# A change to a kernel

A Trainium2 kernel in raw Bass. Each change is traced through the code before it is run; then its result is given, and at the end why.

## The inputs

From the reference program:

~~~python
kernel_name = 'mk_gnn_resnorm_d4_gnn_r8_89de73'
~~~

The reference program's inputs, by name, type and shape:

~~~text
x: float32 [12500, 64]
src: int32 [200000]
dst: int32 [200000]
edge_type_33: int32 [200000]
edge_weight1: float32 [200000, 1]
L0_gnn_relation_emb: float32 [32, 64]
L1_gnn_msg_W: float32 [2, 64, 129]
L1_gnn_msg_b: float32 [2, 64]
L1_gnn_gru_Wih: float32 [2, 192, 64]
L1_gnn_gru_bih: float32 [2, 192]
L1_gnn_gru_Whh: float32 [2, 192, 64]
L1_gnn_gru_bhh: float32 [2, 192]
L2_gnn_W1_l: float32 [64, 16]
L2_gnn_b1: float32 [16]
L2_gnn_W1_r: float32 [64, 16]
L2_gnn_W2_l: float32 [16, 64]
L2_gnn_b2: float32 [64]
L2_gnn_W2_r: float32 [16, 64]
L3_gnn_W1_l: float32 [128, 64]
L3_gnn_b1: float32 [128]
L3_gnn_W1_r: float32 [128, 64]
L3_gnn_W2_l: float32 [64, 128]
L3_gnn_b2: float32 [64]
L3_gnn_W2_r: float32 [64, 128]
~~~

## The kernel

This version passes the check below. Parts that the changes do not touch are left out, as marked.

~~~python
import concourse.bass as bass
from concourse import mybir
from contextlib import ExitStack
FP32 = mybir.dt.float32
BF16 = mybir.dt.bfloat16
I32 = mybir.dt.int32
I16 = mybir.dt.int16
ALU = mybir.AluOpType
ACT = mybir.ActivationFunctionType
AX = mybir.AxisListType
P = 128
D = 64
N = 12500
NB = -(-N // P)
LAST = N - (NB - 1) * P
E = 200000
EP, EC = 125, E // 125
R = 32
G = 32
QG = G // 4
HG = G // 2
# ... lines 22 to 24 left out
GROUPS = 52
TILES = GROUPS * G
assert TILES >= E // P + NB and GROUPS % 2 == 0
ITERS = GROUPS // 2
assert (ITERS - 1) % UNROLL == 0
W = D + 2
TW = 104
C_EE, C_NE, C_IN, C_A, C_PP, C_OM, C_IO, C_KC = range(96, TW)
RW = D + 3
CH = 5
# ... lines 35 to 40 stand in the diff
LC = 2 * KB
LNC = NB // LC
MIN_NORM = 1e-15
MAX_NORM = 1.0 - 0.004
ARTANH_MAX = 1.0 - 1e-7
# ... lines 46 to 50 left out
def build(nc, a, out):
    ctx = ExitStack()
    with ctx:
        def sb(name, shape, dt=FP32):
            return ctx.enter_context(nc.sbuf_tensor(name, shape, dt))
        def sem(name):
            return ctx.enter_context(nc.semaphore(name))
# ... lines 58 to 60 left out
        rel_rows = nc.dram_tensor("rel_rows", (GROUPS, P, G * RW), FP32, kind="Internal").ap()
        head_hots = nc.dram_tensor("head_hots", (2 * GROUPS, P, HG * P), FP32, kind="Internal").ap()
# ... lines 63 to 68 left out
        rows = sb("rows", [P, 2, G, TW])
        onehot = sb("onehot", [P, 2, G, P])
        head0 = sb("head0", [P, G, TW])
        rel0 = sb("rel0", [P, G, RW])
        msg = sb("msg", [P, G, D])
        type_hot = sb("type_hot", [P, 2, G, R])
        sel_t = sb("sel_t", [P, 2, 4 * P])
        pay = sb("pay", [P, 2, G, 4], I32)
        sc = sb("sc", [P, SLOTS, G])
        blocks = sb("blocks", [1, TILES], I16)
        firsts = sb("firsts", [1, 2 * GROUPS], I16)
# ... lines 80 to 82 left out
        ident = sb("ident", [P, P])
        before = sb("before", [P, P], BF16)
# ... lines 85 to 90 left out
        head = [head0[:, :, :], flat_x[:, 0:G * TW].rearrange("p (t c) -> p t c", c=TW)]
        rel = [rel0[:, :, :], flat_x[:, G * TW:G * (TW + RW)].rearrange("p (t c) -> p t c", c=RW)]
# ... lines 93 to 106 left out
        flat_rows = rows[:, :, :, :].rearrange("p a b c -> p (a b c)")
        big = flat_rows[:, 0:NB * D].rearrange("p (b d) -> p b d", d=D)
        y = tab[:, :, :].rearrange("p a b -> p (a b)")[:, 0:NB * D].rearrange("p (b d) -> p b d", d=D)
        flat_hot = onehot[:, :, :, :].rearrange("p a b c -> p (a b c)")
        hist = flat_hot.bitcast(BF16)[0:EP, 0:2 * HC * NB].rearrange("p (h c b) -> p h c b", h=2, b=NB)
        flat_tab = tab[:, :, :].rearrange("p a b -> p (a b)")
        edges_in = acc[:, :, :].rearrange("p a b -> p (a b)").bitcast(I32)[0:EP, 0:4 * EC].rearrange("p (k c) -> p k c", k=4)
        later = flat_hot.bitcast(BF16)[0:EP, 2 * HC * NB:4 * HC * NB].rearrange("p (h c b) -> p h c b", h=2, b=NB)
        stage = flat_rows.bitcast(I32)[:, 0:2 * HC * 4].rearrange("p (h c k) -> p h c k", h=2, k=4)
        keyf = [flat_rows.bitcast(BF16)[0:EP, 800 + EC * k:800 + EC * k + EC] for k in range(2)]
        addr = flat_rows.bitcast(I32)[:, 2100:2100 + 2 * HC].rearrange("p (h c) -> p h c", h=2)
        posf = flat_rows[0:EP, 2200:2200 + HC]
        posi = flat_rows.bitcast(I32)[0:EP, 2250:2250 + 4 * HC].rearrange("p (k c) -> p k c", k=4)
        picked = flat_rows[0:EP, 2500:2500 + CH * NB].rearrange("p (c b) -> p c b", b=NB)
        start_f = flat_rows[:, 3000:3000 + CH * NB].rearrange("p (c b) -> p c b", b=NB)
        count_f = flat_rows[:, 3500:3500 + CH * NB].rearrange("p (c b) -> p c b", b=NB)
# ... lines 123 to 129 left out
        tile_cmp = flat_rows[:, 4900:4900 + TPP * NB].rearrange("p (t b) -> p t b", b=NB)
        flat_msg = msg[:, :, :].rearrange("p a b -> p (a b)")
        fill = flat_msg.bitcast(I32)[:, 0:G * 4].rearrange("p (t k) -> p t k", k=4)
        rel_sq = flat_msg[:, 512:512 + 4 * D].rearrange("p (a b) -> p a b", b=D)
        early = head0[:, :, :].rearrange("p t c -> p (t c)")
# ... lines 135 to 140 stand in the diff
            v = hot[:, at[0]:at[0] + KB * width].rearrange("p (b c) -> p b c", c=width)
            at[0] += KB * width
            return v
        st_us, st_xs = [part(P), part(P)], [part(D + 3), part(D + 3)]
        st_uTs, st_xTs, st_g = [part(P), part(P)], [part(P), part(P)], part(256)
        st_hTs = st_xTs
        st_o = flat_msg[:, 0:KB * D].rearrange("p (b c) -> p b c", c=D)
        hot_half = [flat_msg[:, 0:HG * P], flat_hot[:, 5900:5900 + HG * P]]
        HB = NB // 2
        sq_early = flat_hot[:, 4000:4000 + HB * D].rearrange("p (b d) -> p b d", d=D)
        q_in = flat_hot[:, 4000:4000 + KB * P].rearrange("p (b c) -> p b c", c=P)
        q_turned = flat_hot[:, 5000:5000 + KB * P].rearrange("p (b c) -> p b c", c=P)
        pair = [ctx.enter_context(nc.psum_tensor(f"pair{i}", [P, 1024], FP32)) for i in range(4)]
        bank = [pair[i // 2][:, 512 * (i % 2):512 * (i % 2) + 512] for i in range(8)]
        ps_sel, ps_head = (bank[0], bank[2]), bank[3]
        ps_types, ps_rel = bank[0], (bank[3], bank[0])
        ps_iota = bank[1][:, 0:P]
        ps_mix = bank[1][:, P:2 * P].rearrange("p (k t) -> p k t", k=4)
        ps_weight = bank[0][:, 0:NB]
        ps_half = [p[:, :] for p in pair[2:4]]
# ... lines 161 to 166 stand in the diff
        loads = sem("loads")
        consts_here = sem("consts_here")
        src_here = sem("src_here")
        fill_here = sem("fill_here")
# ... lines 171 to 176 stand in the diff
        S = {}
        for k in range(2):
            for n in ("hist_counted", "count_hot", "start_ready", "ranked", "rank_read", "staged", "hot_ready", "key_hot", "degree_read"):
                S[n, k] = sem(f"{n}_{k}")
            S["sent", k] = [sem(f"sent_{k}_{h}") for h in range(2)]
            for n in ("norms_asked", "norms_done", "q_staged", "q_transposed", "q_copied", "q_made", "q_kept"):
                S[n, k] = sem(f"{n}_{k}")
        loaded = [sem(f"loaded_{h}") for h in range(2)]
        rel_moved = [sem(f"rel_moved_{h}") for h in range(2)]
        hot_moved = [[sem(f"hot_moved_{h}_{u}") for u in range(2)] for h in range(2)]
        transposed, sel_copied = sem("transposed"), sem("sel_copied")
        TURNS = GROUPS * QG
        types_made, types_turned, types_kept, rel_made, rel_kept = (
            sem(x) for x in ("types_made", "types_turned", "types_kept", "rel_made", "rel_kept"))
        hot_made, rows_free, accumulated, scattered = (sem(x) for x in ("hot_made", "rows_free", "accumulated", "scattered"))
        LOADED, HOT, FREE, ADDED, SUMMED = ITERS * 16, GROUPS * 2, GROUPS + 2, GROUPS * 2 + 2, GROUPS * 2
        for n in range(PASSES):
            S["gathered", n] = [sem(f"gathered_{n}_{h}") for h in range(2)]
            if n < 2:
                for m in ("fetched", "fetch_copied", "asked", "answered", "coefficients", "mixed"):
                    S[m, n] = sem(f"{m}_{n}")
        for n in range(3):
            for m in ("blk_staged", "blk_transposed", "blk_copied", "blk_made", "blk_act", "blk_act2", "blk_back"):
                S[m, n + 10] = sem(f"{m}_{n}")
        blk_mid, blk_mid_kept, weights_made, weights_kept = (sem(x) for x in ("blk_mid", "blk_mid_kept", "weights_made", "weights_kept"))
        normed, centred, squared = (sem(x) for x in ("normed", "centred", "squared"))
        block = ctx.enter_context(nc.Block())
        EPB = 5
        def over(v, w):
            return v.unsqueeze(2).to_broadcast([v.shape[0], v.shape[1], w])
# ... lines 207 to 209 left out
        def await_reg(eng, who, s, v):
            eng.wait_ge(s, v)
            eng.sem_inc(tick[who], 1)
        def half(u):
            return slice(HG * u, HG * u + HG)
        def chunk(c):
            return slice(LC * c, LC * c + LC)
        pv = [p.rearrange("(g q t) k -> g q t k", q=P, t=G) for p in payload]
# ... lines 218 to 232 left out
        def _(sp):
            sp.dma_start(edges_in[:, 0, :], a["src"]).then_inc(src_here, 16)
# ... lines 235 to 237 left out
            for k, name in ((1, "dst"), (2, "edge_type_33")):
                sp.dma_start(edges_in[:, k, :], a[name]).then_inc(edges_here, 16)
            sp.dma_start(edges_in[:, 3, :].bitcast(FP32), a["edge_weight1"]).then_inc(edges_here, 16)
            sp.wait_ge(fill_here, 16)
            with sp.Fori(0, GROUPS) as g:
                for k in range(2):
                    sp.dma_start(pv[k][bass.ds(g, 1)].rearrange("a q t k -> (a q) t k"), fill).then_inc(filled, 16)
# ... lines 245 to 262 left out
            def load_pay(k, i, h):
                sp.dma_start(pay[:, h, :, :],
                             pv[k][bass.ds(2 * i + h, 1)].rearrange("a q t k -> (a q) t k")).then_inc(loaded[h], 16)
            def load_rel(i, h):
                sp.dma_start(rel[h].rearrange("p t c -> p (t c)"),
                             rel_rows[bass.ds(2 * i + h, 1)].rearrange("a q c -> (a q) c")).then_inc(rel_moved[h], 16)
            def store_rel(i, h):
                await_reg(sp, "sp", rel_kept, 2 * QG * i + (QG * h + QG))
                sp.dma_start(rel_rows[bass.ds(2 * i + h, 1)].rearrange("a q c -> (a q) c"),
                             rel[h].rearrange("p t c -> p (t c)")).then_inc(rel_moved[h], 16)
            def store_hot(i, h, u):
                await_reg(sp, "sp", types_made, 6 * i + (3 * h + u + 2))
                sp.dma_start(head_hots[bass.ds(4 * i + (2 * h + u), 1)].rearrange("a q c -> (a q) c"), hot_half[u]).then_inc(hot_moved[h][u], 16)
            def load_hot(m, i, h, u, free):
                if free:
                    await_reg(sp, "sp", scattered, 4 * i + (m * SUMMED + 2 * h + u - 3))
                sp.dma_start(onehot[:, h, half(u), :].rearrange("p t n -> p (t n)"),
                             head_hots[bass.ds(4 * i + (2 * h + u), 1)].rearrange("a q c -> (a q) c")).then_inc(hot_moved[h][u], 16)
            def types_pair(i, free):
                for h in range(2):
                    if free:
                        await_reg(sp, "sp", types_made, 6 * i + 3 * (h - 1))
                    load_pay(0, i, h)
                for h in range(2):
                    for u in range(2):
# ... lines 288 to 308 stand in the diff
                            load_rel(i, h)
                            for u in range(2):
                                load_hot(m, i, h, u, True)
                sp.wait_ge(loaded[1], (m + 2) * LOADED)
                sp.wait_ge(loaded[0], (m + 2) * LOADED)
# ... lines 314 to 319 left out
            def store_steps(dst, srcv, s, before_):
                nonlocal stored
                v = dst.rearrange("(b p) c -> p b c", p=P)
                with sp.Fori(0, NITERS) as i:
                    await_reg(sp, "sp", s, i + (before_ + 1))
                    sp.dma_start(v[:, bass.ds(i * KB, KB), :], srcv[:, bass.ds(i * KB, KB), :]).then_inc(stores, 16)
# ... lines 326 to 336 left out
            for h in range(2):
                sp.wait_ge(S["sent", 0][h], GITERS * HC * 16)
            types_pair(0, False)
            with sp.Fori(1, NITERS + 2) as i:
                types_pair(i, True)
            sp.wait_ge(S["q_kept", 0], NITERS)
            store_table(table_hyp, tab[:, :, :])
            with sp.Fori(NITERS + 2, ITERS) as i:
                types_pair(i, True)
            for h in range(2):
                sp.wait_ge(rel_moved[h], LOADED)
# ... lines 348 to 357 stand in the diff
            for t in range(2):
                sp.dma_start(w_cnt[0:D, t, D + 1:D + 2], a["msg_b"][t]).then_inc(x_again, 16)
                sp.dma_start(w_cnt[0:D, t, D + 2:D + 3], a["msg_We"][t]).then_inc(x_again, 16)
                sp.dma_start(w_msg[:, t, :], a["msg_Wx"][t]).then_inc(x_again, 16)
                sp.dma_start(w_ih[0:D, t, :], a["WihT"][t]).then_inc(x_again, 16)
# ... lines 363 to 369 left out
                sp.dma_start(w_c2[0:h, l, 0:D], a[names[2]]).then_inc(x_again, 16)
                sp.dma_start(w_c2[0:h, l, D:P], a[names[3]]).then_inc(x_again, 16)
                sp.dma_start(b_c1[0:h, l:l + 1], a[names[4]]).then_inc(x_again, 16)
            sp.dma_start(b_c2[:, 0, :], a["L2_gnn_b2"].partition_broadcast(P)).then_inc(x_again, 16)
            sp.dma_start(b_c2[:, 1, :], a["L3_gnn_b2"].partition_broadcast(P)).then_inc(x_again, 16)
# ... lines 375 to 392 stand in the diff
                    for c in range(LNC):
                        sp.wait_ge(normed, 3 * LNC + (c + 1))
                        whole = LC * c + LC if c + 1 < LNC else NB - 1
                        sp.dma_start(out[LC * c * P:whole * P, :].rearrange("(b p) d -> p b d", p=P), xs[:, LC * c:whole, :]).then_inc(stores, 16)
# ... lines 397 to 401 left out
        def _(pool):
            pool.wait_ge(filled, 2 * GROUPS * 16)
            for k in range(2):
                sent = S["sent", k]
                with pool.Fori(0, GITERS) as i:
                    for h in range(2):
                        await_reg(pool, "pool", S["staged", k], 2 * i + (h + 1))
                        for c in range(HC):
                            pool.indirect_dma_start(
                                out=payload[k][:, :], out_offset=bass.IndirectOffsetOnAxis(ap=addr[:, h, c:c + 1], axis=0),
                                in_=stage[:, h, c, :], in_offset=None,
                                bounds_check=TILES * P - 1, oob_is_err=False).then_inc(sent[h], 16)
            for k in range(2):
                for h in range(2):
                    pool.wait_ge(S["sent", k][h], GITERS * HC * 16)
            meet(pool, BN["prep0"])
            def gather(m, i, h):
                table, width = (table_hyp, TW) if m < 2 else (table_lin, D)
                await_reg(pool, "pool", loaded[h], 16 * i + ((m + 1) * LOADED + 16))
                await_reg(pool, "pool", rows_free, 2 * i + (m * FREE + h + 1))
                for t in range(G):
                    pool.indirect_dma_start(
                        out=rows[:, h, t, 0:width], out_offset=None, in_=table[:, :],
                        in_offset=bass.IndirectOffsetOnAxis(ap=pay[:, h, t, 0:1], axis=0)).then_inc(S["gathered", m][h], 16)
            def mix(m, g, h):
                for u in range(2):
# ... lines 428 to 430 left out
                    nc.gpsimd.tensor_tensor(rl, rl, over(EO[:, 3, half(u)], D), ALU.mult).then_inc(S["mixed", m], 1)
            def run_pass(m):
                if m < 2:
                    gather(m, 0, 0)
                    gather(m, 0, 1)
                    with pool.Fori(0, ITERS - 1) as i:
# ... lines 437 to 439 left out
                    mix(m, GROUPS - 2, 0)
                    mix(m, GROUPS - 1, 1)
                else:
                    with pool.Fori(0, ITERS) as i:
                        for h in range(2):
                            gather(m, i, h)
                for h in range(2):
                    pool.wait_ge(S["gathered", m][h], ITERS * G * 16)
# ... lines 448 to 462 left out
        def _(pe):
            def count(k, hot_, h, first):
                for c in range(NCH):
                    last = nc.tensor.matmul(ps_total[k][:, 0:CH * NB], ones_bf[0:EP, :],
                                            hot_[:, h, c * CH:c * CH + CH, :].rearrange("p c b -> p (c b)"),
                                            start=first and c == 0, stop=False, skip_group_check=True)
                last.then_inc(S["hist_counted", k], 1)
# ... lines 470 to 474 left out
            def rank(k, i, h):
                await_reg(pe, "pe", S["hot_ready", k], 2 * i + (h + 1))
                for c in range(NCH):
                    hot_c = hist[:, h, c * CH:c * CH + CH, :].rearrange("p c b -> p (c b)")
                    nc.tensor.matmul(place[0:EP, 0:CH * NB], before[0:EP, 0:EP], hot_c,
                                     start=False, stop=False, skip_group_check=True).then_inc(S["ranked", k], 1)
# ... lines 481 to 483 left out
            def degrees(k, i, h, first):
                await_reg(pe, "pe", S["key_hot", k], 2 * i + (h + 1))
                for c in range(HC):
                    last = nc.tensor.matmul(ps_degree[k], key_hot[:, c, :], hist[:, h, c, :],
                                            start=first and c == 0, stop=False, skip_group_check=True)
                last.then_inc(S["degree_read", k], 1)
            def q_step(i):
                one, two, made = ps_q[0]
                await_reg(pe, "pe", S["q_staged", 0], i + 1)
                for j in range(KB):
                    last = nc.tensor.transpose((one, two)[j // 4][0:D, (j % 4) * P:(j % 4) * P + P], q_in[:, j, 0:D], ident[:, :])
                last.then_inc(S["q_transposed", 0], 1)
                await_reg(pe, "pe", S["q_copied", 0], i + 1)
                for j in range(KB):
                    last = nc.tensor.matmul(made[:, j * R:j * R + R], q_turned[0:D, j, :], relT[:, :], start=True, stop=True)
                last.then_inc(S["q_made", 0], 1)
            def make_q():
                one, two, made = ps_q[1]
                def turn_rows(step, after):
                    if after:
                        pe.wait_ge(S["q_copied", 1], step)
                    for j in range(KB):
                        o = (one, two)[j // 4][0:D, (j % 4) * P:(j % 4) * P + P]
                        last = nc.tensor.transpose(o, tab[:, step * KB + j, 0:D], ident[:, :])
                    last.then_inc(S["q_transposed", 1], 1)
                def products(step, h, after):
# ... lines 510 to 512 left out
                    for j in range(KB):
                        last = nc.tensor.matmul(made[:, j * R:j * R + R], st_uTs[h][0:D, j, :], relT[:, :], start=True, stop=True)
                    last.then_inc(S["q_made", 1], 1)
# ... lines 516 to 523 left out
            def types(i, h, first=False):
# ... lines 525 to 527 left out
                for c in range(2):
                    if c:
                        await_reg(pe, "pe", types_kept, 4 * i + (2 * h + 1))
                    for j in range(4):
                        q = 4 * c + j
                        last = nc.tensor.transpose(ps_types[:, j * P:j * P + P],
                                                   type_hot[:, h, 4 * q:4 * q + 4, :].rearrange("p a b -> p (a b)"), ident[:, :])
                    last.then_inc(types_turned, 1)
                await_reg(pe, "pe", types_kept, 4 * i + (2 * h + 2))
                for q in range(QG):
                    if q > 1:
# ... lines 539 to 551 stand in the diff
                degrees(0, 0, h, h == 0)
                pe.wait_ge(S["count_hot", 1], h + 1)
                count(1, later, h, h == 0)
            with pe.Fori(1, GITERS) as i:
                for h in range(2):
                    rank(0, i, h)
                    degrees(0, i, h, False)
                    await_reg(pe, "pe", S["count_hot", 1], 2 * i + (h + 1))
                    count(1, later, h, False)
# ... lines 561 to 568 left out
            with pe.Fori(1, NITERS + 1) as i:
# ... lines 570 to 574 left out
            with pe.Fori(NITERS + 1, GITERS) as i:
# ... lines 576 to 583 left out
            def turn(m, i, h, q):
# ... lines 585 to 589 left out
                for j in range(4):
                    last = nc.tensor.transpose(ps_sel[q % 2][:, j * P:j * P + P], onehot[:, h, 4 * q + j, :], ident[:, :])
                last.then_inc(transposed, 1)
            def fetch(m, g, h, q):
                await_reg(pe, "pe", S["fetch_copied", m], g * QG + (q + 2))
                await_reg(pe, "pe", sel_copied, g * QG + (m * TURNS + q + 1))
                for j in range(4):
                    b = pe.snap(regs[j], min_val=0, max_val=NB - 1)
                    last = nc.tensor.matmul(ps_head[:, j * TW:j * TW + TW], sel_t[:, q % 2, j * P:j * P + P],
                                            flat_tab[:, bass.ds(b * TW, TW)], start=True, stop=True)
                last.then_inc(S["fetched", m], 1)
            def fetch_group(m, i, h):
# ... lines 602 to 604 left out
                for q in range(QG):
                    pe.load(regs, blocks[0:1, bass.ds(g * G + 4 * q, 4)])
# ... lines 607 to 609 left out
            def sum_group(m, g, h):
                hyp = m < 2
                for u in range(2):
                    sums = ps_half[u]
                    pe.load(sum_regs, blocks[0:1, bass.ds(g * G + HG * u, HG)])
                    pe.load(first_reg, firsts[0:1, bass.ds(2 * g + u, 1)])
                    first = pe.snap(first_reg, min_val=0, max_val=NB - HG)
                    await_reg(pe, "pe", accumulated, 2 * g + (m * ADDED + u + 1))
                    for c in range(2):
                        nc.tensor.matmul(sums[:, 512 * c:512 * c + 512], zeros_bf[0:1, :],
                                         ones_bf[0:1, :].unsqueeze(1).to_broadcast([1, 4, P]), start=True, stop=False,
                                         skip_group_check=True)
                    if hyp:
                        await_reg(pe, "pe", S["answered", m], ANSWERS * g + (u + 5))
                    for j in range(HG):
                        t = HG * u + j
                        mv = head[h][:, t, 0:D] if hyp else rows[:, h, t, 0:D]
                        block_ = pe.snap(sum_regs[j], min_val=0, max_val=NB - 1)
                        at = nc.s_assert_within((block_ - first) * D, 0, (HG - 1) * D, skip_runtime_bounds_check_because=
                                                "each block has a tile, so the blocks of tiles in a row differ by one at most")
                        last = nc.tensor.matmul(sums[:, bass.ds(at, D)], onehot[:, h, t, :], mv, start=False, stop=False,
                                                skip_group_check=True)
                        if m == 2:
                            nc.tensor.matmul(ps_weight[:, bass.ds(block_, 1)], onehot[:, h, t, :], rows[:, h, t, D:D + 1],
                                             start=False, stop=False, skip_group_check=True)
                    last.then_inc(scattered, 1)
            def run_pass(m):
                if m < 2:
                    fetch_group(m, 0, 0)
                    with pe.Fori(0, ITERS - 1) as i:
                        fetch_group(m, i, 1)
                        sum_group(m, 2 * i, 0)
                        fetch_group(m, i + 1, 0)
                        sum_group(m, 2 * i + 1, 1)
                    fetch_group(m, ITERS - 1, 1)
                    sum_group(m, GROUPS - 2, 0)
                    sum_group(m, GROUPS - 1, 1)
                else:
                    if m == 2:
                        nc.tensor.matmul(ps_weight, zeros_bf[0:1, :], ones_bf[0:1, 0:NB], start=True, stop=False, skip_group_check=True)
                    with pe.Fori(0, ITERS) as i:
                        for h in range(2):
                            await_reg(pe, "pe", hot_made, 4 * i + (m * HOT + 2 * h + 2))
                            await_reg(pe, "pe", S["gathered", m][h], (i + 1) * (G * 16))
                            sum_group(m, 2 * i + h, h)
                meet(pe, BN[f"pass{m}"])
            def gru_weights():
                pe.wait_ge(x_again, 28 * 16)
                for t in range(2):
                    o = bank[2 + t]
                    nc.tensor.matmul(o[:, 0:3 * D], w_msg[:, t, :], w_ih[0:D, t, :], start=True, stop=True)
                    o = o[0:D + 3, 3 * D:7 * D]
                    nc.tensor.matmul(o[:, 0:3 * D], w_cnt[:, t, :], w_ih[:, t, :], start=True, stop=False, skip_group_check=True)
                    nc.tensor.matmul(o[:, 0:P], ident[0:D + 1, 0:D + 3], w_hh[:, t, 0:P], start=False, stop=True, skip_group_check=True)
                    nc.tensor.matmul(o[:, 3 * D:4 * D], ident[0:D + 1, 0:D + 3], w_hh[:, t, P:3 * D], start=True, stop=True,
                                     skip_group_check=True).then_inc(weights_made, 1)
            def gru(t):
                s = 10 + t
                def turn_blocks(step, h, after):
# ... lines 669 to 671 left out
                    for j in range(KB):
                        nc.tensor.transpose(bank[j // 4][:, (j % 4) * P:(j % 4) * P + P], st_us[h][:, j, :], ident[:, :])
                    for j in range(KB):
                        last = nc.tensor.transpose(bank[2 + j // 4][0:D + 3, (j % 4) * P:(j % 4) * P + P], st_xs[h][:, j, :], ident[:, :])
                    last.then_inc(S["blk_transposed", s], 1)
                def gates(step, h, after):
# ... lines 678 to 680 left out
                    for j in range(KB):
                        o = bank[4 + j // 2][:, (j % 2) * 256:(j % 2) * 256 + 256]
                        nc.tensor.matmul(o, st_xTs[h][0:D + 3, j, :], w_x[:, t, :], start=True, stop=False, skip_group_check=True)
                        last = nc.tensor.matmul(o[:, 0:3 * D], st_uTs[h][:, j, :], w_u[:, t, :], start=False, stop=True, skip_group_check=True)
                    last.then_inc(S["blk_made", s], 1)
# ... lines 686 to 694 left out
            def conv(l):
                s, done = 12, l * NITERS
                def turn_blocks(step, h, after):
# ... lines 698 to 700 left out
                    for j in range(KB):
                        last = nc.tensor.transpose(bank[j // 4][:, (j % 4) * P:(j % 4) * P + P], st_us[h][:, j, :], ident[:, :])
                    last.then_inc(S["blk_transposed", s], 1)
                def first_layer(step, h, after):
# ... lines 705 to 707 left out
                    for b, w in ((0, 4), (4, KB - 4)):
                        last = nc.tensor.matmul(bank[2 + b // 4][:, 0:w * P], w_c1[:, l, :],
                                                st_uTs[h][:, b:b + w, :].rearrange("p b c -> p (b c)"), start=True, stop=True)
                    last.then_inc(blk_mid, 1)
                def second_layer(step, h, after):
# ... lines 713 to 715 left out
                    for j in range(KB):
                        last = nc.tensor.matmul(bank[4 + j // 4][:, (j % 4) * P:(j % 4) * P + P], st_hTs[h][:, j, :], w_c2[:, l, :],
                                                start=True, stop=True)
                    last.then_inc(S["blk_made", s], 1)
# ... lines 720 to 755 left out
        def _(act):
# ... lines 757 to 791 left out
            def run_pass(m):
# ... lines 793 to 795 left out
                act.sem_inc(S["fetch_copied", m], 2)
                def steps(g, h):
                    def copy_sel(q):
                        await_reg(act, "act", transposed, g * QG + (m * TURNS + q + 1))
                        nc.scalar.copy(sel_t[:, q % 2, :], ps_sel[q % 2][:, :]).then_inc(sel_copied, 1)
# ... lines 801 to 868 left out
            for t in range(2):
                nc.scalar.copy(w_u[:, t, :], bank[2 + t][:, 0:3 * D]).then_inc(weights_kept, 1)
                nc.scalar.copy(w_x[:, t, :], bank[2 + t][0:D + 3, 3 * D:7 * D]).then_inc(weights_kept, 1)
            def copy_turned(s, h, both):
                u, xT = st_uTs[h], st_xTs[h][0:D + 3]
                nc.scalar.copy(u[:, 0:4, :], bank[0][:, :].rearrange("p (b c) -> p b c", c=P))
                last = nc.scalar.copy(u[:, 4:KB, :], bank[1][:, 0:(KB - 4) * P].rearrange("p (b c) -> p b c", c=P))
                if both:
                    nc.scalar.copy(xT[:, 0:4, :], bank[2][0:D + 3, :].rearrange("p (b c) -> p b c", c=P))
                    last = nc.scalar.copy(xT[:, 4:KB, :], bank[3][0:D + 3, 0:(KB - 4) * P].rearrange("p (b c) -> p b c", c=P))
                last.then_inc(S["blk_copied", s], 1)
            def gru(t):
# ... lines 881 to 884 left out
                def gates(step, h, more):
                    await_reg(act, "act", S["blk_made", s], step + 1)
                    await_reg(act, "act", S["blk_back", s], step + 1)
                    for b in range(4):
# ... lines 889 to 891 left out
                        last = nc.scalar.copy(st_g[:, 2 * b:2 * b + w, P:256], v[:, :, P:256])
                    last.then_inc(S["blk_act", s], 1)
# ... lines 894 to 908 left out
            def conv(l):
# ... lines 910 to 913 left out
                def hidden(step, h, after):
# ... lines 915 to 917 left out
                    for b, w in ((0, 4), (4, KB - 4)):
                        last = nc.scalar.activation(st_hTs[h][:, b:b + w, :], bank[2 + b // 4][:, 0:w * P].rearrange("p (b c) -> p b c", c=P),
                                                    ACT.Relu, bias=b_c1[:, l:l + 1])
                    last.then_inc(blk_mid_kept, 1)
# ... lines 922 to 949 left out
        def _(dve):
            V = nc.vector
            def tt(o, x, y_, op, last=True):
                r = V.tensor_tensor(o, x, y_, op)
                if last:
# ... lines 955 to 978 left out
            V.tensor_copy(ps_sort_iota, iota[:, :])
            tt(start_f.rearrange("p c b -> p (c b)")[:, 0:P], ident[:, :], iota[:, :], ALU.mult)
# ... lines 981 to 983 left out
            V.tensor_scalar(start_f.rearrange("p c b -> p (c b)")[:, 0:2 * HC], iota[:, 0:2 * HC], 0.0, float(TILES * P), ALU.mult, ALU.add)
            V.tensor_scalar(bucket[:, 0, 0:1], stat[:, 0, 0:1], float(TPP), None, ALU.mult)
            dve.drain()
            V.tensor_scalar(addr.rearrange("p h c -> p (h c)"), start_f.rearrange("p c b -> p (c b)")[:, 0:2 * HC], stat[:, 0, 0:1], None, ALU.add)
# ... lines 988 to 990 left out
            def make_hist(k, hot_, h, c0):
                V.tensor_tensor(hot_[:, h, :, :], over(keyf[k][:, bass.ds(c0, HC)], NB),
                                ps_sort_iota[0:EP, 0:NB].unsqueeze(1).to_broadcast([EP, HC, NB]), ALU.is_equal)
            def make_key(k):
                V.tensor_scalar(key_early, edges_in[:, k, :], 7, None, ALU.arith_shift_right)
                dve.drain()
# ... lines 997 to 1003 stand in the diff
                ts(bucket[:, 2, :], bucket[:, 1, :], float(P - 1), ALU.add)
                V.tensor_copy(bucket_i[:, 0, :], bucket[:, 2, :])
                dve.drain()
                V.tensor_scalar(bucket_i[:, 1, :], bucket_i[:, 0, :], 7, None, ALU.arith_shift_right)
# ... lines 1008 to 1011 left out
                V.tensor_tensor_scan(bucket[:, 4, :], bucket[:, 3, :], bucket[:, 2, :], 0.0, ALU.mult, ALU.add)
                dve.drain()
                tt(bucket[:, 5, :], bucket[:, 4, :], bucket[:, 2, :], ALU.subtract)
                ts(start_f[:, 0, :], bucket[:, 5, :], float(P), ALU.mult)
                for c in range(1, CH):
                    tt(start_f[:, c, :], start_f[:, c - 1, :], count_f[:, c - 1, :], ALU.add)
                tt(tile_cmp, over(stat[:, 5, 0:TPP], NB), bucket[:, 4, :].unsqueeze(1).to_broadcast([P, TPP, NB]), ALU.is_ge)
# ... lines 1019 to 1023 left out
            def rank(k, i, h):
                c0 = i * (2 * HC) + h * HC
                make_hist(k, hist, h, c0)
                dve.drain().then_inc(S["hot_ready", k], 1)
                await_reg(dve, "dve", S["sent", k][h], i * (HC * 16))
                V.tensor_copy(stage[0:EP, h, :, 0], edges_in[:, 1 - k, bass.ds(c0, HC)])
                V.tensor_scalar(stage[0:EP, h, :, 1], edges_in[:, k, bass.ds(c0, HC)], P - 1, None, ALU.bitwise_and)
                V.tensor_copy(stage[0:EP, h, :, 2], edges_in[:, 2, bass.ds(c0, HC)])
                V.tensor_copy(stage[0:EP, h, :, 3].bitcast(FP32), edges_in[:, 3, bass.ds(c0, HC)].bitcast(FP32))
                dve.drain()
                for c in range(NCH):
                    await_reg(dve, "dve", S["ranked", k], (2 * i + h) * NCH + (c + 1))
                    V.tensor_tensor(picked, bank[1][0:EP, 0:CH * NB].rearrange("p (c b) -> p c b", b=NB),
                                    hist[:, h, c * CH:c * CH + CH, :], ALU.mult).then_inc(S["rank_read", k], 1)
                    dve.drain()
                    rsum(posf[:, c * CH:c * CH + CH], picked)
                V.tensor_copy(posi[:, 0, :], posf)
                dve.drain()
                V.tensor_scalar(posi[:, 1, :], posi[:, 0, :], P - 1, 5, ALU.bitwise_and, ALU.logical_shift_left)
                V.tensor_scalar(posi[:, 2, :], posi[:, 0, :], 7, G - 1, ALU.arith_shift_right, ALU.bitwise_and)
                V.tensor_scalar(posi[:, 3, :], posi[:, 0, :], -(P * G), None, ALU.bitwise_and)
                dve.drain()
                V.tensor_tensor(posi[:, 1, :], posi[:, 1, :], posi[:, 2, :], ALU.bitwise_or)
                dve.drain()
                V.tensor_tensor(addr[0:EP, h, :], posi[:, 1, :], posi[:, 3, :], ALU.bitwise_or)
                dve.drain().then_inc(S["staged", k], 1)
                await_reg(dve, "dve", S["degree_read", k], 2 * i + h)
# ... lines 1051 to 1061 stand in the diff
            ts(none_early, type_early, 0.0, ALU.is_equal)
# ... lines 1063 to 1073 stand in the diff
                make_hist(1, later, h, h * HC)
                dve.drain().then_inc(S["count_hot", 1], 1)
            with dve.Fori(1, GITERS) as i:
                for h in range(2):
                    rank(0, i, h)
                    await_reg(dve, "dve", S["hist_counted", 1], 2 * i + (h - 1))
                    make_hist(1, later, h, i * (2 * HC) + h * HC)
                    dve.drain().then_inc(S["count_hot", 1], 1)
            starts(1)
            def squares_early(v, o):
                for b in range(0, NB, HB):
                    tt(sq_early, v[:, b:b + HB, :], v[:, b:b + HB, :], ALU.mult)
# ... lines 1086 to 1091 left out
            def prepare(k):
# ... lines 1093 to 1101 left out
                tt(stat[:, 4, :], stat[:, 2, :], stat[:, 3, :], ALU.mult)
# ... lines 1103 to 1105 left out
                tt(stat[:, 2, :], stat[:, 4, :], stat[:, 4, :], ALU.mult)
                tt(stat[:, 2, :], stat[:, 2, :], stat[:, 0, :], ALU.mult)
                V.tensor_copy(tab[:, :, C_PP], stat[:, 2, :])
                ts(stat[:, 3, :], stat[:, 2, :], -1.0, ALU.mult, 1.0, ALU.add)
# ... lines 1110 to 1113 left out
            def q_step(i):
                V.tensor_copy(q_in[:, :, 0:D], tab[:, bass.ds(i * KB, KB), 0:D])
                dve.drain().then_inc(S["q_staged", 0], 1)
                keep_q(i, 0)
            def keep_q(i, k):
                await_reg(dve, "dve", S["q_made", k], i + 1)
                V.tensor_copy(tab[:, bass.ds(i * KB, KB), D:D + R], ps_q[k][2][:, 0:KB * R].rearrange("p (b c) -> p b c", c=R))
                dve.drain().then_inc(S["q_kept", k], 1)
            def make_q():
                with dve.Fori(0, NITERS) as i:
# ... lines 1124 to 1138 left out
            for h in range(2):
                dve.wait_ge(S["sent", 0][h], GITERS * HC * 16)
# ... lines 1141 to 1162 left out
            for k in range(2):
                dve.wait_ge(S["degree_read", k], 2 * GITERS)
# ... lines 1165 to 1176 left out
            def messages(m, g, h, aside):
# ... lines 1178 to 1314 left out
                dve.drain().then_inc(rows_free, 1)
# ... lines 1316 to 1322 left out
            def make_half_hot(m, i, h, u):
# ... lines 1324 to 1328 left out
                dve.drain().then_inc(hot_made, 1)
            def make_hot(m, i, h):
                await_reg(dve, "dve", loaded[h], 16 * i + ((m + 1) * LOADED + 16))
                V.tensor_tensor(onehot[:, h, :, :], over(pay[:, h, :, 1], P),
                                ps_iota.unsqueeze(1).to_broadcast([P, G, P]), ALU.is_equal)
                if m == 2:
                    V.tensor_copy(rows[:, h, :, D], pay[:, h, :, 3].bitcast(FP32))
                dve.drain().then_inc(hot_made, 2)
            def sum_made(m, g, u):
                await_reg(dve, "dve", scattered, 2 * g + (m * SUMMED + u + 1))
            def add_half(m, g, u):
                dve.load(reg, firsts[0:1, bass.ds(2 * g + u, 1)])
                at = bass.ds(dve.snap(reg, min_val=0, max_val=NB - HG) * D, HG * D)
                V.tensor_tensor(flat_acc[:, at], flat_acc[:, at], ps_half[u], ALU.add)
                dve.drain().then_inc(accumulated, 1)
            def add_sums(m, g):
                for u in range(2):
                    sum_made(m, g, u)
                    add_half(m, g, u)
            def hyp_group(m, i, h, aside):
                await_reg(dve, "dve", S["gathered", m][h], (i + 1) * (G * 16))
# ... lines 1350 to 1352 left out
            def run_pass(m):
                dve.sem_inc(rows_free, 2)
# ... lines 1355 to 1357 left out
                dve.sem_inc(accumulated, 2)
                if m < 2:
# ... lines 1360 to 1375 left out
                    with dve.Fori(0, (ITERS - 1) // UNROLL) as j:
                        for k in range(UNROLL):
                            i = UNROLL * j + k
                            hyp_group(m, i, 1, turnover(i, 0))
                            hyp_group(m, i + 1, 0, turnover(i, 1))
                    hyp_group(m, ITERS - 1, 1, add_only(GROUPS - 2))
                    add_sums(m, GROUPS - 1)
                else:
# ... lines 1384 to 1395 stand in the diff
                ts(stat[:, 2, :], degree[:, :, 0], 1.0, ALU.max)
                recip(stat[:, 2, :], stat[:, 2, :])
                squares(k, acc, stat[:, 0, :])
                dve.drain().then_inc(S["norms_asked", k], 1)
                dve.wait_ge(S["norms_done", k], n0)
                tt(stat[:, 1, :], stat[:, 1, :], stat[:, 2, :], ALU.mult)
                ts(stat[:, 1, :], stat[:, 1, :], 1e-12, ALU.max)
                recip(stat[:, 3, :], stat[:, 1, :])
                tt(stat[:, 2, :], stat[:, 2, :], stat[:, 3, :], ALU.mult)
                tt(tab[:, :, 0:D] if k == 0 else acc[:, 0:NB, :], acc[:, 0:NB, :], over(stat[:, 2, :], D), ALU.mult)
            def layernorm(n, v, ask_s, done_s, done_n):
                rsum(stat[:, 2, :], v)
                ts(stat[:, 2, :], stat[:, 2, :], 1.0 / D, ALU.mult)
                for c in range(LNC):
                    V.tensor_tensor(v[:, chunk(c), :], v[:, chunk(c), :], over(stat[:, 2, chunk(c)], D), ALU.subtract)
                    dve.drain().then_inc(centred, 1)
                squares(n + 2, v, stat[:, 0, :])
                ts(stat[:, 0, :], stat[:, 0, :], 1.0 / D, ALU.mult, LN_EPS, ALU.add)
# ... lines 1414 to 1416 left out
                for c in range(LNC):
                    V.tensor_tensor(xs[:, chunk(c), :], v[:, chunk(c), :], over(stat[:, 1, chunk(c)], D), ALU.mult)
# ... lines 1419 to 1422 left out
            dve.sem_inc(S["q_staged", 1], 1)
            tt(stat[:, 3, :], stat[:, 2, :], stat[:, 2, :], ALU.mult)
            tt(stat[:, 0, :], stat[:, 0, :], stat[:, 3, :], ALU.mult)
# ... lines 1426 to 1437 left out
            stt(acc[:, 0:NB, :], tab[:, :, 0:D], 0.5, acc[:, 0:NB, :], ALU.mult, ALU.add)
            stt(acc[:, 0:NB, :], xs, 1.25, acc[:, 0:NB, :], ALU.mult, ALU.add)
            layernorm(0, acc[:, 0:NB, :], S["norms_asked", 1], S["norms_done", 1], 4)
            meet(dve, BN["hop1"])
            def gru(t):
                s = 10 + t
                xin = xs if t == 0 else y
                dve.sem_inc(S["blk_back", s], 1)
# ... lines 1446 to 1558 left out
~~~

## The check

Each version is built for the chip and then run in the instruction-level simulator with its race detector on. The run must end, and the outputs must be finite and agree with the reference within bounds. A version can fail by a data race, a semaphore race, a deadlock, NaN or inf, wrong values, a read of memory that it has not written, or a refusal by the build. The simulator fills memory that was never written with NaN and refuses most reads of bytes that still belong to an earlier tile.

## Change 1, to the kernel above

~~~diff
--- before.py
+++ after.py
@@ -35,6 +35,10 @@
 HC = 40
 NCH = HC // CH
 GITERS = EC // HC // 2
+HI, LO = 13, 8
+PARTS = 5
+PC = EC // PARTS
+assert PC % CH == 0 and HI * LO >= NB
 KB = 7
 NITERS = NB // KB
 assert NITERS * KB == NB and NITERS % 2 == 0
@@ -135,6 +139,13 @@
         key_early = early.bitcast(I32)[0:EP, 0:EC]
         type_early = early.bitcast(BF16)[0:EP, 2 * EC:3 * EC]
         key_hot = early.bitcast(BF16)[0:EP, 0:HC * P].rearrange("p (c n) -> p c n", n=P)
+        hi_key = type_hot[:, :, :, :].rearrange("p a b c -> p (a b c)").bitcast(BF16)[0:EP, 0:EC]
+        lo_key = sel_t[:, :, :].rearrange("p a b -> p (a b)").bitcast(BF16)[0:EP, 0:EC]
+        digit_room = flat_hot.bitcast(BF16)[0:EP, 0:2 * PC * (HI + LO)].rearrange("p (h n) -> p h n", h=2)
+        hi_hot = digit_room[:, :, 0:PC * HI].rearrange("p h (c v) -> p h c v", v=HI)
+        lo_hot = digit_room[:, :, PC * HI:PC * (HI + LO)].rearrange("p h (c v) -> p h c v", v=LO)
+        by_class = flat_msg[0:CH * HI, 900:900 + CH * HI * LO]
+        ones_f = flat_msg[0:CH * HI, 1500:1500 + P]
         none_early = early.bitcast(BF16)[0:EP, 3 * EC:4 * EC]
         hot = flat_hot
         def part(width, at=[0]):
@@ -161,6 +172,7 @@
         ps_sort_iota = bank[2][:, 3 * P:4 * P]
         ps_degree = [bank[7][:, P * k:P * k + NB] for k in range(2)]
         ps_total = [bank[0], bank[3]]
+        ps_digits = bank[4][0:CH * HI, 0:CH * LO]
         ps_q = [(bank[4], bank[5], bank[6]), (bank[0], bank[1], bank[2])]
         tick = {k: sem(f"tick_{k}") for k in ("sp", "pool", "dve", "act", "pe")}
         arrived = sem("arrived")
@@ -171,6 +183,7 @@
         edges_here = sem("edges_here")
         filled = sem("filled")
         rows_here = sem("rows_here")
+        classes_ready = sem("classes_ready")
         stores = sem("stores")
         cleared = sem("cleared")
         x_again = sem("x_again")
@@ -288,21 +301,19 @@
                         store_hot(i, h, u)
                 for h in range(2):
                     store_rel(i, h)
+            def first_lists(k):
+                for h in range(2):
+                    load_pay(k, 0, h)
             def run_pass(m, k):
                 if m < 2:
                     for h in range(2):
-                        sp.wait_ge(rows_free, m * FREE + h + 1)
-                        load_pay(k, 0, h)
                         load_rel(0, h)
                         for u in range(2):
                             load_hot(m, 0, h, u, False)
-                with sp.Fori(1 if m < 2 else 0, ITERS) as i:
+                with sp.Fori(1, ITERS) as i:
                     for h in range(2):
-                        if m < 2:
-                            await_reg(sp, "sp", S["gathered", m][h], i * (G * 16))
-                            await_reg(sp, "sp", hot_made, 4 * i + (m * HOT + 2 * h - 2))
-                        else:
-                            await_reg(sp, "sp", rows_free, 2 * i + (m * FREE + h + 1))
+                        await_reg(sp, "sp", S["gathered", m][h], i * (G * 16))
+                        await_reg(sp, "sp", hot_made, 4 * i + (m * HOT + 2 * h - 2))
                         load_pay(k, i, h)
                         if m < 2:
                             await_reg(sp, "sp", S["coefficients", m], MIXES * 2 * i + MIXES * (h - 1))
@@ -348,10 +359,13 @@
                 for u in range(2):
                     sp.wait_ge(hot_moved[h][u], LOADED)
             meet(sp, BN["prep0"])
+            first_lists(0)
             run_pass(0, 0)
+            first_lists(0)
             store_steps(table_hyp, tab, S["q_kept", 1], 0)
             meet(sp, BN["hop0"])
             run_pass(1, 0)
+            first_lists(0)
             sp.wait_ge(cleared, 2)
             sp.dma_start(xs[:, 0:NB - 1, :], a["x"][0:(NB - 1) * P, :].rearrange("(b p) d -> p b d", p=P)).then_inc(x_again, 16)
             sp.dma_start(xs[0:LAST, NB - 1, :], a["x"][(NB - 1) * P:N, :]).then_inc(x_again, 16)
@@ -375,18 +389,22 @@
             store_normed(0)
             meet(sp, BN["hop1"])
             run_pass(2, 0)
+            first_lists(0)
             store_steps(table_lin, y, S["blk_back", 10], 1)
             meet(sp, BN["gru0"])
             run_pass(3, 0)
+            first_lists(1)
             load_rowoff(1)
             store_normed(1)
             meet(sp, BN["gru1"])
             for l in range(2):
                 run_pass(4 + 2 * l, 1)
+                first_lists(1)
                 store_steps(table_lin, big, S["blk_back", 12], l * NITERS)
                 meet(sp, BN[f"c{l}a"])
                 run_pass(5 + 2 * l, 1)
                 if l == 0:
+                    first_lists(1)
                     store_normed(2)
                     meet(sp, BN["c0b"])
                 else:
@@ -539,13 +557,16 @@
                         await_reg(pe, "pe", rel_kept, 2 * QG * i + (QG * h + q - 1))
                     nc.tensor.matmul(ps_rel[q % 2][:, 0:4 * RW], type_t[:, q, :], relblk[:, :, :].rearrange("p a b -> p (a b)"),
                                      start=True, stop=True).then_inc(rel_made, 1)
-            for h in range(2):
-                pe.wait_ge(S["count_hot", 0], h + 1)
-                count(0, hist, h, h == 0)
-            with pe.Fori(0, GITERS - 1) as i:
-                for h in range(2):
-                    await_reg(pe, "pe", S["count_hot", 0], 2 * i + (h + 3))
-                    count(0, hist, h, False)
+            for part in range(PARTS):
+                pe.wait_ge(S["count_hot", 0], part + 1)
+                for c in range(0, PC, CH):
+                    last = nc.tensor.matmul(ps_digits, hi_hot[:, part % 2, c:c + CH, :].rearrange("p c v -> p (c v)"),
+                                            lo_hot[:, part % 2, c:c + CH, :].rearrange("p c v -> p (c v)"),
+                                            start=part + c == 0, stop=False, skip_group_check=True)
+                last.then_inc(S["hist_counted", 0], 1)
+            pe.wait_ge(classes_ready, 1)
+            nc.tensor.matmul(ps_total[0][:, 0:CH * NB], ones_f, by_class.rearrange("p (c b) -> p c b", c=CH)[:, :, 0:NB],
+                             start=True, stop=True).then_inc(S["hist_counted", 0], 1)
             place_from_start(0)
             for h in range(2):
                 rank(0, 0, h)
@@ -997,7 +1018,14 @@
                 V.tensor_copy(keyf[k], key_early)
                 dve.drain()
             def starts(k):
-                dve.wait_ge(S["hist_counted", k], 2 * GITERS)
+                if k == 0:
+                    dve.wait_ge(S["hist_counted", 0], PARTS)
+                    V.tensor_tensor(by_class.rearrange("p (c v w) -> p c v w", c=CH, v=HI),
+                                    ps_digits.rearrange("p (c w) -> p c w", c=CH).unsqueeze(2).to_broadcast([CH * HI, CH, HI, LO]),
+                                    ident[0:CH * HI, 0:CH * HI].rearrange("p (c v) -> p c v", c=CH).unsqueeze(3).to_broadcast([CH * HI, CH, HI, LO]),
+                                    ALU.mult)
+                    dve.drain().then_inc(classes_ready, 1)
+                dve.wait_ge(S["hist_counted", k], 2 * GITERS if k else PARTS + 1)
                 V.tensor_copy(count_f.rearrange("p c b -> p (c b)"), ps_total[k][:, 0:CH * NB])
                 dve.drain()
                 rsum(bucket[:, 1, :], count_f.rearrange("p c b -> p b c"))
@@ -1051,11 +1079,26 @@
                 V.tensor_tensor(key_hot, over(stage[0:EP, h, :, 1], P),
                                 ps_sort_iota[0:EP, :].unsqueeze(1).to_broadcast([EP, HC, P]), ALU.is_equal)
                 dve.drain().then_inc(S["key_hot", k], 1)
+            V.memset(ones_f, 1.0)
             dve.wait_ge(src_here, 16)
+            V.tensor_scalar(key_early, edges_in[:, 0, :], 10, None, ALU.arith_shift_right)
+            dve.drain()
+            V.tensor_copy(hi_key, key_early)
+            dve.drain()
+            V.tensor_scalar(key_early, edges_in[:, 0, :], 7, LO - 1, ALU.arith_shift_right, ALU.bitwise_and)
+            dve.drain()
+            V.tensor_copy(lo_key, key_early)
+            dve.drain()
+            for part in range(PARTS):
+                h, cols = part % 2, slice(part * PC, part * PC + PC)
+                if part > 1:
+                    dve.wait_ge(S["hist_counted", 0], part - 1)
+                V.tensor_tensor(hi_hot[:, h, :, :], over(hi_key[:, cols], HI),
+                                ps_sort_iota[0:EP, 0:HI].unsqueeze(1).to_broadcast([EP, PC, HI]), ALU.is_equal)
+                V.tensor_tensor(lo_hot[:, h, :, :], over(lo_key[:, cols], LO),
+                                ps_sort_iota[0:EP, 0:LO].unsqueeze(1).to_broadcast([EP, PC, LO]), ALU.is_equal)
+                dve.drain().then_inc(S["count_hot", 0], 1)
             make_key(0)
-            for h in range(2):
-                make_hist(0, hist, h, h * HC)
-                dve.drain().then_inc(S["count_hot", 0], 1)
             dve.wait_ge(edges_here, 48)
             V.tensor_copy(type_early, edges_in[:, 2, :])
             dve.drain()
@@ -1063,11 +1106,6 @@
             stt(type_early, none_early, float(R), type_early, ALU.mult, ALU.add)
             V.tensor_copy(edges_in[:, 2, :], type_early)
             make_key(1)
-            with dve.Fori(0, GITERS - 1) as i:
-                for h in range(2):
-                    await_reg(dve, "dve", S["hist_counted", 0], 2 * i + (h + 1))
-                    make_hist(0, hist, h, i * (2 * HC) + (h + 2) * HC)
-                    dve.drain().then_inc(S["count_hot", 0], 1)
             starts(0)
             for h in range(2):
                 rank(0, 0, h)
@@ -1384,12 +1422,18 @@
                     if m in (5, 7):
                         tt(y, y, b_c2[:, m // 2 - 2, :].unsqueeze(1).to_broadcast([P, NB, D]), ALU.add)
                         tt(y, y, xs, ALU.add)
-                    with dve.Fori(0, ITERS) as i:
-                        for h in range(2):
-                            make_hot(m, i, h)
-                            await_reg(dve, "dve", S["gathered", m][h], (i + 1) * (G * 16))
-                            add_sums(m, 2 * i + h)
-                            dve.sem_inc(rows_free, 1)
+                    def add_group(g):
+                        add_sums(m, g)
+                        dve.sem_inc(rows_free, 1)
+                    make_hot(m, 0, 0)
+                    with dve.Fori(0, ITERS - 1) as i:
+                        make_hot(m, i, 1)
+                        add_group(2 * i)
+                        make_hot(m, i + 1, 0)
+                        add_group(2 * i + 1)
+                    make_hot(m, ITERS - 1, 1)
+                    add_group(GROUPS - 2)
+                    add_group(GROUPS - 1)
                 meet(dve, BN[f"pass{m}"])
             def hop(k, n0):
                 dve.sem_inc(centred, LNC)
~~~

### Trace

1. Hunks in order.
 - Constants `HI, LO = 13, 8`, `PARTS`, `PC`.
 - New views: `hi_key` (type_hot), `lo_key` (sel_t), `digit_room` (onehot), `by_class` and `ones_f` (msg).
 - `ps_digits` in bank 4.
 - Semaphore `classes_ready`.
 - SP: `first_lists`; rows_free waits dropped; one loop from 1 for all passes; calls of `first_lists`.
 - PE: digit matmuls replace the `count(0, ...)` loops.
 - DVE `starts`: diagonal mask, new count.
 - DVE: digit one-hots replace hist(0) counting.
 - DVE passes m >= 2: one-hot made a group ahead, gathered wait removed.

2. Sizes. EC = 1600, PC = 320, 320 % 5 = 0, 13*8 = 104 >= 98. `digit_room` needs 2*320*21 = 13440 bf16 of 16384. `hi_key` takes 1600 of 4096, `lo_key` 1600 of 2048. `by_class` is columns 900 to 1420 and `ones_f` 1500 to 1628 of 2048; `fill` (0:128) and `rel_sq` (512:768) are disjoint. No allocation grows.

3. Digits. A src below 12500 shifted by 10 is at most 12, so 13 values suffice; `7, LO - 1, arith_shift_right, bitwise_and` gives the low three bits of the block, the operator pair that `rank` uses on I32. Both are exact in bf16. Each `key_early` write, copy and rewrite has a drain between. `make_key(0)` rewrites `key_early` only after the lo copy drained. `ps_sort_iota` is written earlier, with drains between.

4. Do PE and DVE hand the two digit buffers over correctly? DVE fills parts 0 and 1 freely; part 2 waits `hist_counted >= 1`, part 3 waits 2, part 4 waits 3. Part p reuses the buffer of p-2, whose matmuls raise the count to p-1. PE waits `count_hot >= part + 1`, raised on a drain. The Trainium skill states that matmuls complete in program order, so the increment on the last covers the part. The handover is sound.

5. Is the mathematics the old count? `ps_digits` is 65 x 40: row (c,v), column (c',w). The first matmul alone has start; the output covers 65 partitions, so three quadrants of bank 4, and later parts write the same place. The mask `ident` at [(c,v),(c',v')] keeps c = c' and v = v', so by_class row (c,v) holds the count in slot (c, v*8+w) only. Ones over 65 rows give slot (c, b) on all 128 partitions. The old class was column mod 5 because HC = 40 is a multiple of 5; parts of 320 columns give the same class. `[:, :, 0:NB]` drops slots 98 to 103, empty since 12499 >> 7 = 97. Output is 490 fp32, inside one bank. Counts match the old result.

6. Are the operands legal? The mask `tensor_tensor` has one PSUM and one SBUF input, three free dims each (5, 13, 8), steps of zero by broadcast; the skill's VectorE state page gives the instruction three 3-D patterns, and the partition comes from dim 0. PSUM is given one tensor input only. The last matmul has fp32 on both sides, 65 rows, a 3-D moving operand with a 2-D output, as the zeroing matmul in `sum_group` has. `ones_f` and `by_class` are written by DVE before `classes_ready`, which is on a drain. Legal.

7. Does the second use of `hist_counted` mislead a wait? PE raises it to 5, waits `classes_ready`, then raises it to 6; DVE waits 5, computes, then waits 6. All increments come from PE, in order. No cycle: classes_ready depends on 5 only.

8. Reuse of onehot: `hist` and `later` overlay `digit_room`. The first writes are in `rank(0, 0, h)` and `make_hist(1, ...)`, after `starts(0)` saw 6, so every digit matmul is done. The columns of msg that hold `by_class` and `ones_f` are next written in the types phase, later again on DVE. Bank 4's printed other user, `ps_q[0]`, begins in loop trip 1 of the rank loop. Early users in left-out lines cannot be checked.

9. Names: `for part in range(PARTS)` shadows the helper `part` only inside the engine functions; the helper's printed calls are in `build` itself. Fine.

10. Pay loads without rows_free: can `first_lists` overwrite pay while pass m still reads it? It follows `run_pass`. The end of SP's `run_pass` is left out (314 to 319), but `EPB = 5` and the `meet` of DVE and PE at `pass{m}` indicate SP meets there too, before returning. All pay readers of pass m lie before that meeting. No printed work between passes touches pay. Closed on that basis.

11. The removed wait also stood before `load_rel(0, h)` and `load_hot(m, 0, ...)`. DVE raised rows_free by 2 as its first act in `run_pass`, so it ordered only DVE work between the preceding meeting and that line. SP has passed `prep0` or `hop0` before these loads, so DVE's work before that meeting is ordered. Any DVE work between the two is not printed.

12. Counts of `loaded[h]`: each pass takes one load from `first_lists` and 51 from `Fori(1, 52)`, 52*16 = LOADED. Calls precede passes 0, 1, 2, 3 with list 0 and 4, 5, 6, 7 with list 1; after pass 7 there is none. `(m + 2) * LOADED` holds.

13. Loop waits for m >= 2. Load (i,h) waits gathered i*G*16, so gather (i-1,h) has read its offsets, and hot_made 4i + m*HOT + 2h - 2. make_hot (i-1,h) ends at m*HOT + 4(i-1) + 2h + 2, the same number. At i = 1, h = 0 that is 2 above the base. Both readers of pay, including the column-3 copy at m = 2, are done.

14. DVE order: hot(0,0); hot(i,1), add(2i), hot(i+1,0), add(2i+1); tail hot(51,1), add(102), add(103). hot(i+1,0) overwrites onehot half 0 after add(2i) waited for both `scattered` counts; hot(i+1,1) follows add(2i+1). The m = 2 write to column D of rows has the same ordering, and gather writes columns 0:D only. The removed gathered wait protected no DVE read; PE waits gathered itself before `sum_group`.

15. Deadlock? hot(i,1) needs load (i,1), hence gather (i-1,1), needing rows_free for groups up to 2i-3; add(2i-1) precedes it on DVE. hot(i+1,0) needs gather (i,0), already consumed by group 2i. In trip 0, hot(0,1) needs only the prefetched list. rows_free still totals 2 + 104 = FREE. It progresses to the tail.

16. Weighing: no step ends in a fault. The riskiest new access is the pay prefetch across passes, closed by the pass meeting of all five engines; next the reuse of onehot for digits, closed by the wait for PARTS + 1. Left-out early users of bank 4, type_hot and sel_t are the residue. The forecast is a pass.

Verdict before the run: it passes the check (chance of passing: 82 in 100).

### Result

The version failed with a data race.

~~~text
RaceCondition: Single-core race (core 0)
WRITE(onehot) without proper synchronization with prior op READ(onehot) which is PE instruction #16824, but this WRITE is only synchronized with PE instructions through #16823.
Prior Instruction I-12814 :  PE Matmult out=[dt.float32@pair0_set:R[PE_tmp_12812][[1024, 128], [1, 1]]] in=[dt.float32@rows_set+3288:[[6656, 128], [1, 1]], dt.float32@onehot_set+3968:[[8192, 128], [1, 128]]] start_tensor_calc=False stop_tensor_calc=False tile_size=(128, 128) tile_position=(0, 0) 
Current Instruction I-26926 : DVE TensorTensor out=[dt.float32@onehot_set:[[8192, 128], [1, 4096]]] in=[dt.int32@pay_set+1:[[256, 128], [4, 32], [0, 128]], dt.float32@pair0_set+512:[[1024, 128], [0, 32], [1, 128]]] op=AluOpType.is_equal 
~~~

## Trying a fix

The message pairs DVE's `make_hot` for half 0 (`pay_set+1`, iota in `pair0_set+512`) with a PE matmul reading `onehot_set+3968`, tile 31 of half 0, and `rows_set+3288`, which is 31*104 + 64, column D. That is the `ps_weight` matmul of pass 2. In `sum_group` it follows the sums matmul kept in `last`, so `last.then_inc(scattered, 1)` covers PE through #16823 and leaves #16824 out. The old loop rewrote half 0 only after the sums of the half 1 group, whose later increments covered it. The change's `make_hot(m, i + 1, 0)` follows `add_group(2 * i)` directly; `make_hot(m, i, 1)` has the same gap after `add_group(2 * i - 1)`, for its column D copy too. The increment can sit on the final reader; fixing the producer cures both halves and keeps the lookahead.

~~~diff
--- before.py
+++ after.py
@@ -652,5 +652,5 @@
                                                 skip_group_check=True)
                         if m == 2:
-                            nc.tensor.matmul(ps_weight[:, bass.ds(block_, 1)], onehot[:, h, t, :], rows[:, h, t, D:D + 1],
+                            last = nc.tensor.matmul(ps_weight[:, bass.ds(block_, 1)], onehot[:, h, t, :], rows[:, h, t, D:D + 1],
                                              start=False, stop=False, skip_group_check=True)
                     last.then_inc(scattered, 1)
~~~

At m == 2 the increment now sits on the weight matmul of tile 31 or 15, and matmuls complete in order, so it covers the sums matmul too. Both halves of `onehot` and column D are then free when `make_hot` runs. There is still one increment per half, so no count or space moves, and other passes are unchanged. The risk left is a second fault in passes 2 to 7, which share the new prefetch and the dropped gathered wait. Chance of passing: 88 in 100.

The patched version passed the check.

The run confirms that an increment on the last reader removes the reported race, and no second fault showed; it was not run on a chip. The single hunk was tested alone. The patch cures the fault. It gives up no part of the change: each `scattered` increment in pass 2 now covers one more matmul, and the second one of a group gives the order that the rewrite of `onehot` needs. The message named half 0 only, but the same increment serves half 1 and column `D`.

## Why change 1 failed

The rule is that an increment on a matmul signals that matmul and the matmuls before it, and none after it. The message shows this, and the Trainium skill's PSUM and TensorE pages support it: updates fire on completion, and matmuls complete in program order. Before the change, a later group's `scattered` wait protected the lines.

On a chip nothing orders the pair. However, `add_half`'s 1024-column add stands between the wait and the overwrite, so actual harm there is unclear.

The trace in hindsight. Step 14 went wrong: "hot(i+1,0) overwrites onehot half 0 after add(2i) waited for both `scattered` counts". It assumed that `scattered` covers every read of `onehot`; the printed `if m == 2:` branch assigns nothing to `last`. "The m = 2 write to column D of rows has the same ordering" offers no protection for the same reason, since that matmul also reads `rows[:, h, t, D:D + 1]`. A race on that write is likely too, though the message does not name it; the patched version covers it. Step 14's "hot(i+1,1) follows add(2i+1)" is no protection either: for half 1 the newest wait is again group 2i+1's own `scattered`, one matmul short.

Several numbers are also wrong. `ITERS = GROUPS // 2` is 26, so step 12 should have 25 loop loads plus one, and `LOADED` = 26*16 = 416. Step 14's tail is hot(25,1), add(50), add(51). Step 15's `FREE` is 52 + 2 = 54. Step 16's "all five engines" rests on meetings not all printed. Step 8's "Bank 4's printed other user, `ps_q[0]`" is incomplete: `ps_half[0]` in `sum_group`, `gates` in `gru` and `second_layer` in `conv` also write bank 4, all of them later, and the trip in which `q_step` begins is not printed.

To carry over. When a buffer is rewritten earlier than before, find the instruction whose completion increment the rewrite now waits for, and check that no read of the old contents, a conditional one included, is issued after it; a later group's wait may have been what covered that read.
